# A change to a kernel

A Trainium2 kernel in Tile. Each change is traced through the code before it is run; then its result is given, and at the end why.

## The kernel

This version passes the check below.

~~~python
from contextlib import ExitStack
import concourse.bass as bass
import concourse.tile as tile
from concourse import mybir
from concourse.bass import ds
from concourse.masks import make_identity
from concourse._compat import with_exitstack
F32 = mybir.dt.float32
BF16 = mybir.dt.bfloat16
I32 = mybir.dt.int32
AF = mybir.ActivationFunctionType
ALU = mybir.AluOpType
ENG = mybir.EngineType
PSUM = bass.MemoryType.PSUM
DRAM = bass.MemoryType.DRAM
P = 128
C = 4
H = P // C
PAIR = 7
VIS = PAIR // 2 + 2
CHUNKS = 10
EPS = 1e-5
LEAD = 0x40000000
FAR = 1.0e6
def sort_plan(width):
    full = 1
    while full < width:
        full *= 2
    blocks = width // P
    def signs(a, n, s):
        if n == P:
            return {a // P: s} if a < width else {}
        h = n // 2
        if a + h >= width:
            return signs(a, h, s)
        return {**signs(a, h, -s), **signs(a + h, h, s)}
    block_sign = signs(0, full, 1)
    merges = []
    k = 8
    while (1 << (k - 7)) <= full:
        half = 1 << (k - 8)
        neg, keep = [], []
        for a in range(0, width, 2 * half):
            both = a + half < width
            (neg if both else keep).append((a, min(half, width - a)))
            if both:
                keep.append((a + half, min(half, width - a - half)))
        steps = []
        d = half
        while d >= 1:
            pairs, rest = [], []
            for a in range(0, width, 2 * d):
                n = max(0, min(d, width - a - d))
                if n:
                    pairs.append((a, a + d, n))
                if n < d and a + n < width:
                    rest.append((a + n, min(d - n, width - a - n)))
            steps.append((d, pairs, rest))
            d //= 2
        merges.append((k, half, neg, keep, steps))
        k += 1
    return blocks, block_sign, merges
def merged(ranges):
    out = []
    for a, n in ranges:
        if out:
            s, step, c, m = out[-1]
            if m == n and (c == 1 or a == s + step * c):
                out[-1] = (s, a - s if c == 1 else step, c + 1, m)
                continue
        out.append((a, 0, 1, n))
    return out
def view(t, r):
    a, step, c, n = r
    dims = [list(t.ap[0])] + ([[step, c]] if c > 1 else []) + [[1, n]]
    return bass.AP(tensor=t.tensor, offset=t.offset + a, ap=dims)
@with_exitstack
def kernel_body(
    ctx: ExitStack,
    tc: tile.TileContext,
    x: bass.AP,
    src: bass.AP,
    dst: bass.AP,
    w_l: bass.AP,
    b_l: bass.AP,
    w_r: bass.AP,
    w_self: bass.AP,
    b_self: bass.AP,
    w_neigh: bass.AP,
    b_neigh: bass.AP,
    gamma: bass.AP,
    beta: bass.AP,
    out: bass.AP,
):
    nc = tc.nc
    N, D = x.shape
    E = src.shape[0]
    NK = D // P
    NB = (N + P - 1) // P
    BITS = N.bit_length()
    NONE = (1 << BITS) - 1
    M = (E + P - 1) // P
    W = (M + P - 1) // P * P
    NW = (2 * M + PAIR - 1) // PAIR
    Q = (NW + 2 * C - 1) // (2 * C) * 2
    NP = N + P
    ctx.enter_context(tc.manual_schedule())
    const = ctx.enter_context(tc.tile_pool(name="const", bufs=1))
    dram = ctx.enter_context(tc.tile_pool(name="dram", bufs=1, space=DRAM))
    h_d = dram.tile([NP, D], F32, name="h_d")
    acc_d = dram.tile([NB * P, D + 1], F32, name="acc_d")
    iota = const.tile([P, P], F32, name="iota")
    nc.gpsimd.iota(iota, pattern=[[1, P]], base=0, channel_multiplier=0,
                   allow_small_or_imprecise_dtypes=True)
    ident = const.tile([P, P], F32, name="ident")
    make_identity(nc, ident)
    pidx = const.tile([P, 1], F32, name="pidx")
    nc.gpsimd.iota(pidx, pattern=[[0, 1]], base=0, channel_multiplier=1,
                   allow_small_or_imprecise_dtypes=True)
    slot = const.tile([P, 1], F32, name="slot")
    for c in range(C):
        nc.vector.tensor_scalar(slot[c * H:(c + 1) * H], pidx[c * H:(c + 1) * H], float(-H * c),
                                None, op0=ALU.add)
    ones = const.tile([P, P], F32, name="ones")
    nc.vector.memset(ones, 1.0)
    ones_b = const.tile([P, 1], BF16, name="ones_b")
    nc.vector.memset(ones_b, 1.0)
    eps = const.tile([P, 1], F32, name="eps")
    nc.vector.memset(eps, EPS)
    last, mid = [const.tile([P, P], F32, name=n) for n in ("last", "mid")]
    for t, row in ((last, P - 1), (mid, P // 2 - 1)):
        nc.vector.tensor_scalar(t, ones, pidx, None, op0=ALU.mult)
        nc.vector.tensor_scalar(t, t, float(row), None, op0=ALU.is_equal)
    def row_bcast(v, name):
        t = const.tile([P, D], F32, name=name)
        nc.scalar.dma_start(t, bass.AP(tensor=v.tensor, offset=v.offset, ap=[[0, P], [1, D]]))
        return t
    def load_weights(wa, wb, layer):
        pair = []
        for w, tag in ((wa, "wa"), (wb, "wb")):
            t = const.tile([P, NK, D], F32, name=f"{tag}{layer}")
            nc.scalar.dma_start(t, w.rearrange("(k p) o -> p k o", p=P))
            pair.append(t)
        return pair
    def both(o, a, b, op):
        nc.vector.scalar_tensor_tensor(o, a, 1.0, b, op0=ALU.mult, op1=op)
    blocks, block_sign, merges = sort_plan(W)
    sign0 = const.tile([P, W], F32, name="sign0")
    def make_signs(pool):
        def parity(t, n, name):
            u = pool.tile(list(t.shape), I32, name=name)
            for s in (4, 2, 1):
                nc.vector.tensor_scalar(u, t, s, None, op0=ALU.logical_shift_right)
                nc.vector.tensor_tensor(t, t, u, op=ALU.bitwise_xor)
            nc.vector.tensor_scalar(t, t, 1, None, op0=ALU.bitwise_and)
            f = u.bitcast(F32)
            nc.vector.tensor_copy(f, t)
            if n % 2:
                nc.vector.tensor_scalar(f, f, 2.0, -1.0, op0=ALU.mult, op1=ALU.add)
            else:
                nc.vector.tensor_scalar(f, f, -2.0, 1.0, op0=ALU.mult, op1=ALU.add)
            return f
        col = pool.tile([P, 1], I32, name="col")
        nc.gpsimd.iota(col, pattern=[[0, 1]], base=0, channel_multiplier=1)
        by_col = parity(col, 7, "pc")
        low = pool.tile([P, P], I32, name="low")
        nc.gpsimd.iota(low, pattern=[[1, P]], base=0, channel_multiplier=0)
        nc.vector.tensor_scalar(low, low, 1, None, op0=ALU.logical_shift_right)
        by_low = parity(low, 6, "pl")
        for b in range(blocks):
            nc.vector.tensor_scalar(sign0[:, b * P:(b + 1) * P], by_low, by_col,
                                    float(block_sign[b]), op0=ALU.mult, op1=ALU.mult)
    class Sorter:
        def __init__(self, key, val, layer, pool, ps):
            self.pool, self.ps, self.layer = pool, ps, layer
            self.key, self.val = key, val
            self.cur = None
            self.padded = const.tile([P, 1 + W], F32, name=f"node{layer}")
            self.node = self.padded[:, 1:]
            self.idx = const.tile([P, W], I32, name=f"idx{layer}")
            self.lo = const.tile([P, C * Q + 1], F32, name=f"lo{layer}")
            self.lo_i = const.tile([1, C * Q + 1], I32, name=f"lo_i{layer}")
            self.rel = const.tile([P, Q, VIS, C], F32, name=f"rel{layer}")
            self.flag = const.tile([1, 1], I32, name=f"flag{layer}")
        def fresh(self):
            return self.pool.tile([P, W], F32, name="srt", bufs=2)
        def load(self):
            a = self.pool.tile([P, W], I32, name="key_i")
            b = self.pool.tile([P, W], I32, name="val_i")
            full, rem = E // P, E % P
            for t, v, fill in ((a, self.key, NONE), (b, self.val, 0)):
                nc.vector.memset(t, fill)
                nc.sync.dma_start(t[:, :full], v[:full * P].rearrange("(p c) -> p c", p=P))
                if rem:
                    nc.sync.dma_start(t[:rem, full:full + 1],
                                      v[full * P:].rearrange("(p c) -> p c", c=1))
            nc.vector.tensor_scalar(a, a, BITS, LEAD, op0=ALU.logical_shift_left,
                                    op1=ALU.bitwise_or)
            nc.vector.tensor_tensor(a, a, b, op=ALU.bitwise_or)
            self.cur = self.fresh()
            nc.vector.tensor_tensor(self.cur, a.bitcast(F32), sign0, op=ALU.mult)
        def step(self, d, pairs, rest):
            old, new = self.cur, self.fresh()
            los = merged([(a, n) for a, b, n in pairs])
            his = merged([(b, n) for a, b, n in pairs])
            assert [r[1:] for r in los] == [r[1:] for r in his]
            for lo, hi in zip(los, his):
                A, B, X, Y = view(old, lo), view(old, hi), view(new, lo), view(new, hi)
                both(X, A, B, ALU.min)
                both(Y, A, B, ALU.max)
            for r in merged(rest):
                nc.vector.tensor_copy(view(new, r), view(old, r))
            self.cur = new
        def low_steps(self, k):
            d = 1 << (min(k, 7) - 1)
            while d >= 1:
                yield False, lambda d=d: self.step(
                    d, [(a, a + d, d) for a in range(0, W, 2 * d)], [])
                d //= 2
        def turn(self, neg, keep):
            p = self.ps.tile([P, 2 * D], F32, name="turn")
            for b in range(blocks):
                nc.tensor.transpose(p[:, b * P:(b + 1) * P], self.cur[:, b * P:(b + 1) * P], ident)
            new = self.fresh()
            if neg:
                for (eng, scale), ranges in ((("act", -1.0), neg), (("dve", 1.0), keep)):
                    for r in merged(ranges):
                        if eng == "act":
                            nc.scalar.mul(view(new, r), view(p, r), scale)
                        else:
                            nc.vector.tensor_copy(view(new, r), view(p, r))
            else:
                nc.scalar.copy(new[:, :D], p[:, :D])
                nc.vector.tensor_copy(new[:, D:W], p[:, D:W])
            self.cur = new
        def runs(self):
            yield False, self.load
            for k in range(1, 8):
                yield from self.low_steps(k)
                if k < 7:
                    yield False, lambda k=k: self.flip(k)
            for k, half, neg, keep, steps in merges:
                yield True, lambda neg=neg, keep=keep: self.turn(neg, keep)
                for st in steps:
                    yield False, lambda st=st: self.step(*st)
                yield True, lambda: self.turn(None, None)
                yield from self.low_steps(k)
            def end():
                self.turn(None, None)
                self.unpack()
            yield True, end
        def flip(self, k):
            v = self.cur.rearrange("p (c s) -> p c s", s=2 << k)[:, :, :1 << k]
            nc.vector.tensor_scalar(v, v, -1.0, None, op0=ALU.mult)
        def as_given(self):
            full = M - 1
            ints, f32 = [], []
            for i, (v, fill, skip) in enumerate(((self.key, NONE, 0), (self.val, 0, 0),
                                                 (self.key, NONE, 1))):
                t = self.pool.tile([P, blocks, P], I32, name=("key_i", "val_i", "next_i")[i])
                nc.vector.memset(t[:, full // P:, :], fill)
                eng = nc.sync
                a = full // P
                if a:
                    eng.dma_start(t[:, :a, :], v[skip:skip + a * P * P]
                                  .rearrange("(b p c) -> p b c", p=P, c=P))
                b = full % P
                if b:
                    eng.dma_start(t[:b, a, :], v[skip + a * P * P:skip + full * P]
                                  .rearrange("(p c) -> p c", c=P))
                r = E - full * P - skip
                if r:
                    eng.dma_start(t[b:b + 1, a, :r], v[skip + full * P:E].unsqueeze(0))
                ints.append(t)
                if i < 2:
                    f = self.pool.tile([P, blocks, P], F32, name="srt", bufs=2)
                    nc.vector.tensor_copy(f, t)
                    f32.append(f)
            for f, o in zip(f32, (self.node, self.idx)):
                p = self.ps.tile([P, 2 * D], F32, name="turn")
                for b in range(blocks):
                    nc.tensor.transpose(p[:, b * P:(b + 1) * P], f[:, b, :], ident)
                nc.scalar.copy(o[:, :D], p[:, :D])
                nc.vector.tensor_copy(o[:, D:W], p[:, D:W])
            nxt = ints[2]
            nc.vector.tensor_tensor(nxt, ints[0], nxt, op=ALU.is_gt)
            worst = self.pool.tile([P, 1], F32, name="worst")
            nc.vector.tensor_reduce(worst, nxt.rearrange("p b c -> p (b c)"),
                                    axis=mybir.AxisListType.X, op=ALU.max)
            p = self.ps.tile([P, 2 * D], F32, name="turn")
            nc.tensor.matmul(p[:1, :1], worst, ones[:, :1], start=True, stop=True)
            self.mixed = const.tile([1, 1], I32, name=f"mixed{self.layer}")
            nc.vector.tensor_copy(self.mixed, p[:1, :1])
        def unpack(self):
            k = self.cur.bitcast(I32)
            nc.vector.tensor_scalar(self.idx, k, NONE, None, op0=ALU.bitwise_and)
            n = self.pool.tile([P, W], I32, name="key_i")
            nc.vector.tensor_scalar(n, k, BITS, NONE, op0=ALU.logical_shift_right,
                                    op1=ALU.bitwise_and)
            nc.vector.tensor_copy(self.node, n)
        def place(self):
            lo, pad = self.lo, self.padded
            nc.vector.memset(pad[:, 0:1], float(NONE))
            ends = self.ps.tile([P, 2 * D], F32, name="turn")
            ne, no = (NW + 1) // 2, NW // 2
            half = PAIR // 2 + 1
            for a, sel, off, n in ((0, last, 0, ne), (D // 2, mid, half, no),
                                   (D, last, PAIR - 1, ne - 1), (D + D // 2, last, half - 1, no)):
                nc.tensor.matmul(ends[:, a:a + n], sel, bass.AP(
                    tensor=pad.tensor, offset=pad.offset + off,
                    ap=[list(pad.ap[0]), [PAIR, n]]), start=True, stop=True)
            nc.vector.memset(lo, float(N))
            nc.vector.tensor_copy(view(lo, (0, 2, ne, 1)), ends[:, :ne].unsqueeze(2))
            nc.vector.tensor_copy(view(lo, (1, 2, no, 1)),
                                  ends[:, D // 2:D // 2 + no].unsqueeze(2))
            nc.vector.memset(lo[:, 0:1], 0.0)
            nc.vector.tensor_copy(self.lo_i, lo[:1, :])
            bad = self.pool.tile([1, 2 * NW + C], F32, name="bad")
            nc.vector.memset(bad, 0.0)
            nc.vector.tensor_tensor(bad[:, :NW], lo[:1, 1:NW + 1], lo[:1, :NW], op=ALU.subtract)
            nc.vector.tensor_scalar(bad[:, :NW], bad[:, :NW], float(H), None, op0=ALU.is_gt)
            one = lo[:1, :]
            nc.vector.tensor_tensor(bad[:, NW:NW + ne - 1].unsqueeze(2),
                                    view(one, (2, 2, ne - 1, 1)),
                                    ends[:1, D:D + ne - 1].unsqueeze(2), op=ALU.is_equal)
            nc.vector.tensor_tensor(bad[:, NW + ne - 1:2 * NW - 1].unsqueeze(2),
                                    view(one, (1, 2, no, 1)),
                                    ends[:1, D + D // 2:D + D // 2 + no].unsqueeze(2),
                                    op=ALU.is_equal)
            for i, e in enumerate([Q * c for c in range(1, C)] + [NW]):
                t = bad[:, 2 * NW - 1 + i:2 * NW + i]
                nc.vector.tensor_tensor(t, lo[:1, e:e + 1], lo[:1, e - 2:e - 1], op=ALU.subtract)
                nc.vector.tensor_scalar(t, t, float(H), None, op0=ALU.is_lt)
            nbad = self.pool.tile([1, 1], F32, name="nbad")
            nc.vector.tensor_reduce(nbad, bad, axis=mybir.AxisListType.X, op=ALU.add)
            nc.vector.tensor_copy(self.flag, nbad)
            for c in range(C):
                for i, off in ((0, 0), (1, half)):
                    nodes = bass.AP(tensor=pad.tensor, offset=pad.offset + PAIR * Q // 2 * c + off,
                                    ap=[list(pad.ap[0]), [PAIR, Q // 2], [1, VIS]])
                    rel = self.rel.rearrange("p (q i) v c -> p q i v c", i=2)[:, :, i, :, c]
                    first = view(lo, (c * Q + i, 2, Q // 2, 1))
                    nc.vector.tensor_tensor(rel, nodes, first.to_broadcast([P, Q // 2, VIS]),
                                            op=ALU.subtract)
    def drain(runs):
        for _, trace in runs:
            trace()
    def layer_norm(y, v, nr, work):
        stats = work.tile([P, nc.vector.BN_STATS_DIM], F32, name="stats")
        nc.vector.bn_stats(stats[:nr], v)
        mv = work.tile([P, nc.vector.BN_AGGR_DIM], F32, name="mv")
        nc.vector.bn_aggr(mv[:nr], stats[:nr])
        rstd = work.tile([P, 1], F32, name="rstd")
        nc.scalar.activation(rstd[:nr], mv[:nr, 1:2], AF.Sqrt, bias=eps[:nr])
        nc.vector.reciprocal(rstd[:nr], rstd[:nr])
        nc.vector.tensor_scalar(y, v, mv[:nr, 0:1], rstd[:nr], op0=ALU.subtract, op1=ALU.mult)
    biases = {}
    def finish0(nr, po, own, some, work):
        po = po[:nr]
        nc.vector.scalar_tensor_tensor(po, biases["bl"][:nr], some[:nr], po,
                                       op0=ALU.mult, op1=ALU.add)
        v = work.tile([P, D], F32, name="v", bufs=1)
        both(v[:nr], po, own[:nr], ALU.add)
        y = work.tile([P, D], F32, name="y")
        layer_norm(y[:nr], v[:nr], nr, work)
        return y
    def finish1(nr, po, own, some, work):
        po = po[:nr]
        nc.vector.scalar_tensor_tensor(po, biases["bn"][:nr], some[:nr], po,
                                       op0=ALU.mult, op1=ALU.add)
        both(po, po, biases["bs"][:nr], ALU.add)
        nc.vector.scalar_tensor_tensor(po, po, 0.0, own[:nr], op0=ALU.max, op1=ALU.add)
        layer_norm(po, po, nr, work)
        both(po, po, biases["ga"][:nr], ALU.mult)
        both(po, po, biases["be"][:nr], ALU.add)
        y = work.tile([P, D], F32, name="y")
        both(y[:nr], po, own[:nr], ALU.add)
        layer_norm(y[:nr], y[:nr], nr, work)
        return y
    def inverse(deg, nr, work):
        inv = work.tile([P, 1], F32, name="inv")
        nc.vector.tensor_scalar(inv[:nr], deg, 1.0, None, op0=ALU.max)
        nc.vector.reciprocal(inv[:nr], inv[:nr])
        some = work.tile([P, 1], F32, name="some")
        nc.vector.tensor_scalar(some[:nr], deg, 1.0, None, op0=ALU.min)
        return inv, some
    def transposed(v, nr, name, work, ps):
        p = ps.tile([P, NK, P], F32, name="tp")
        for k in range(NK):
            nc.tensor.transpose(p[:, k, :nr], v[:nr, k * P:(k + 1) * P], ident[:nr, :nr])
        t = work.tile([P, NK, P], F32, name=name)
        nc.scalar.copy(t[:, :, :nr], p[:, :, :nr])
        return t
    def project(po, aT, w, nr, first, end):
        for k in range(NK):
            nc.tensor.matmul(po[:nr], aT[:, k, :nr], w[:, k, :],
                             start=first and k == 0, stop=end and k == NK - 1)
    def grouped(s, table, w_n, w_s, layer, finish, dest, other):
        with tc.tile_pool(name=f"g{layer}", bufs=2) as work, tc.tile_pool(
            name=f"gp{layer}", bufs=1, space=PSUM
        ) as ps:
            chunks, hots, state = {}, {}, {}
            cols = ps.tile([P, H], F32, name="cols")
            nc.vector.tensor_copy(cols, iota[:, :H])
            def windows(g):
                return [c for c in range(C) if c * Q + g < NW]
            def own_tiles(g):
                half = PAIR // 2 + 1
                return range(g // 2 * PAIR + (half if g % 2 else 0),
                             g // 2 * PAIR + (PAIR if g % 2 else half))
            def gather(t, m):
                nc.gpsimd.indirect_dma_start(
                    out=t, out_offset=None, in_=table,
                    in_offset=bass.IndirectOffsetOnAxis(ap=s.idx[:, m:m + 1], axis=0))
            def fetch(g):
                for t in ([-1] if g == 0 else []) + list(own_tiles(g)):
                    rows = work.tile([P, C, D], F32, name="rows", bufs=CHUNKS)
                    chunks[t] = {}
                    for c in windows(g):
                        m = c * (Q // 2 * PAIR) + t
                        if 0 <= m < M:
                            gather(rows[:, c, :], m)
                            chunks[t][c] = rows[:, c, :]
            def visit_tiles(g):
                t = own_tiles(g)
                return range(t.start - 1, t.stop)
            def match(g):
                hot = work.tile([P, VIS * C, H], F32, name="hot")
                n = len(visit_tiles(g)) * C
                both(hot[:, :n], s.rel[:, g].rearrange("p v c -> p (v c)")[:, :n].unsqueeze(2)
                     .to_broadcast([P, n, H]),
                     cols.unsqueeze(1).to_broadcast([P, n, H]), ALU.is_equal)
                hots[g] = hot
            def shrink(g):
                hb = work.tile([P, VIS * C, H], BF16, name="hotb", bufs=1)
                n = len(visit_tiles(g)) * C
                nc.scalar.copy(hb[:, :n], hots[g][:, :n])
                hots[g] = (hots[g], hb)
            def start(w, t):
                return nc.values_load(
                    s.lo_i[:1, w:w + 1], engines=[ENG.SP], min_val=0, max_val=t.shape[0] - H,
                    skip_runtime_bounds_check_because="the windows hold: N - H at most, or N "
                    "in a table of N + 128")
            def slots(g, beyond):
                n = H * len(windows(g))
                r = work.tile([P, 1], F32, name="r")
                for c in windows(g):
                    a, w = H * c, c * Q + g
                    nc.vector.tensor_scalar(r[a:a + H], slot[a:a + H], s.lo[a:a + H, w:w + 1],
                                            None, op0=ALU.add)
                    if beyond:
                        far = work.tile([P, 1], F32, name="far")
                        nc.vector.tensor_scalar(far[a:a + H], r[a:a + H],
                                                s.lo[a:a + H, w + 1:w + 2], FAR,
                                                op0=ALU.is_ge, op1=ALU.mult)
                        both(r[a:a + H], r[a:a + H], far[a:a + H], ALU.add)
                if not beyond:
                    nc.vector.tensor_scalar(r[:n], r[:n], float(N - 1), None, op0=ALU.min)
                i = work.tile([P, 1], I32, name="ri")
                nc.vector.tensor_copy(i[:n], r[:n])
                return i
            def begin(g):
                n = H * len(windows(g))
                own = work.tile([P, D], F32, name="own", bufs=3)
                state[g] = {"nr": n, "own": own}
                if g == (NW - 1) % Q and table.shape[0] < NP:
                    nc.gpsimd.indirect_dma_start(
                        out=own[:n], out_offset=None, in_=table,
                        in_offset=bass.IndirectOffsetOnAxis(ap=slots(g, False)[:n, :1], axis=0))
                    return
                for c in windows(g):
                    nc.sync.dma_start(own[H * c:H * (c + 1)],
                                      table[ds(start(c * Q + g, table), H), :])
            def visits(g, some):
                if "agg" not in state[g]:
                    state[g]["agg"] = ps.tile([P, D], F32, name="agg", bufs=2)
                agg, hot = state[g]["agg"], hots[g][0]
                for v, t in list(enumerate(visit_tiles(g)))[some]:
                    for c in windows(g):
                        ts = [u for u in visit_tiles(g) if c in chunks[u]]
                        if t in ts:
                            nc.tensor.matmul(agg[H * c:H * (c + 1), :], hot[:, C * v + c, :],
                                             chunks[t][c], start=t == ts[0], stop=t == ts[-1])
            def count(g):
                st, hb = state[g], hots[g][1]
                nr = st["nr"]
                deg = ps.tile([P, 1], F32, name="deg")
                n = len(visit_tiles(g))
                for v in range(n):
                    nc.tensor.matmul(deg[:nr],
                                     hb[:, C * v:C * v + nr // H, :].rearrange("p c h -> p (c h)"),
                                     ones_b, start=(v == 0), stop=(v == n - 1))
                st["inv"], st["some"] = inverse(deg[:nr], nr, work)
            def average(g):
                st = state[g]
                nr = st["nr"]
                st["mean"] = work.tile([P, D], F32, name="mean")
                nc.scalar.mul(st["mean"][:nr], st["agg"][:nr], st["inv"][:nr])
            def turn(g, v):
                st = state[g]
                st[v + "T"] = transposed(st[v], st["nr"], v + "T", work, ps)
            def dense(g, v):
                st = state[g]
                if v == "own":
                    st["po"] = ps.tile([P, D], F32, name="po", bufs=1 + layer)
                project(st["po"], st[v + "T"], w_s if v == "own" else w_n, st["nr"],
                        v == "own", v == "mean")
            def store(g):
                st = state.pop(g)
                nr = st["nr"]
                y = finish(nr, st["po"], st["own"], st["some"], work)
                if g in (Q - 1, (NW - 1) % Q):
                    nc.gpsimd.indirect_dma_start(
                        out=dest,
                        out_offset=bass.IndirectOffsetOnAxis(ap=slots(g, True)[:nr, :1], axis=0),
                        in_=y[:nr], in_offset=None, bounds_check=N - 1, oob_is_err=False)
                    return
                put = []
                for c in windows(g):
                    put.append(nc.sync.dma_start(dest[ds(start(c * Q + g, dest), H), :],
                                                 y[H * c:H * (c + 1)]))
                    for p in put[:-1]:
                        tc.declare_no_dep(put[-1].ins, p.ins, reason="the windows hold: H rows "
                                          "from a window end before the next part of the nodes")
            runs = list(other)
            def more(count, tensor):
                while runs and count and runs[0][0] == tensor:
                    runs.pop(0)[1]()
                    count -= 1
            match(0)
            shrink(0)
            fetch(0)
            begin(0)
            for g in range(Q + 1):
                if g + 1 < Q:
                    fetch(g + 1)
                    match(g + 1)
                    begin(g + 1)
                if g < Q:
                    visits(g, slice(0, 2))
                if g:
                    turn(g - 1, "mean")
                    dense(g - 1, "own")
                if g < Q:
                    visits(g, slice(2, 3))
                if g:
                    dense(g - 1, "mean")
                if g < Q:
                    turn(g, "own")
                    visits(g, slice(3, None))
                    count(g)
                    average(g)
                if g:
                    store(g - 1)
                more(1, True)
                if g + 1 < Q:
                    shrink(g + 1)
                more(5, False)
            drain(runs)
    def plain(s, table, w_n, w_s, layer, finish, dest):
        with tc.tile_pool(name=f"p{layer}", bufs=1) as work, tc.tile_pool(
            name=f"pp{layer}", bufs=1, space=PSUM
        ) as ps:
            zero = work.tile([P, D + 1], F32, name="zero")
            nc.vector.memset(zero, 0.0)
            for b in range(NB):
                nc.sync.dma_start(acc_d[b * P:(b + 1) * P, :], zero)
            tri = work.tile([P, P], F32, name="tri")
            nc.vector.tensor_scalar(tri, iota, pidx, None, op0=ALU.is_gt)
            with tc.For_i(0, M, 1) as t:
                n = work.tile([P, 1], F32, name="n")
                nc.vector.tensor_copy(n, s.node[:, ds(t, 1)])
                i = work.tile([P, 1], I32, name="i")
                nc.vector.tensor_copy(i, s.idx[:, ds(t, 1)])
                rows = work.tile([P, D], F32, name="rows1")
                nc.gpsimd.indirect_dma_start(
                    out=rows, out_offset=None, in_=table,
                    in_offset=bass.IndirectOffsetOnAxis(ap=i[:, :1], axis=0))
                nb = work.tile([P, P], F32, name="nb")
                nc.vector.tensor_scalar(nb, ones, n, None, op0=ALU.mult)
                pt = ps.tile([P, P], F32, name="pt")
                nc.tensor.transpose(pt, nb, ident)
                same = work.tile([P, P], F32, name="same")
                nc.vector.tensor_scalar(same, pt, n, None, op0=ALU.is_equal)
                before = work.tile([P, P], F32, name="before")
                nc.vector.tensor_tensor(before, same, tri, op=ALU.mult)
                sums = ps.tile([P, 3 * D], F32, name="sums")
                nc.tensor.matmul(sums[:, :D], same, rows, start=True, stop=True)
                nc.tensor.matmul(sums[:, D:D + 1], same, ones[:, :1], start=True, stop=True)
                nc.tensor.matmul(sums[:, 2 * D:2 * D + 1], before, ones[:, :1],
                                 start=True, stop=True)
                a = work.tile([P, 1], F32, name="a")
                nc.vector.tensor_scalar(a, sums[:, 2 * D:2 * D + 1], 1.0, FAR, op0=ALU.min,
                                        op1=ALU.mult)
                nc.vector.tensor_tensor(a, a, n, op=ALU.add)
                ai = work.tile([P, 1], I32, name="ai")
                nc.vector.tensor_copy(ai, a)
                got = work.tile([P, D + 1], F32, name="got")
                nc.vector.memset(got, 0.0)
                nc.gpsimd.indirect_dma_start(
                    out=got, out_offset=None, in_=acc_d,
                    in_offset=bass.IndirectOffsetOnAxis(ap=ai[:, :1], axis=0),
                    bounds_check=N - 1, oob_is_err=False)
                nc.vector.tensor_tensor(got, got, sums[:, :D + 1], op=ALU.add)
                nc.gpsimd.indirect_dma_start(
                    out=acc_d, out_offset=bass.IndirectOffsetOnAxis(ap=ai[:, :1], axis=0),
                    in_=got, in_offset=None, bounds_check=N - 1, oob_is_err=False)
        with tc.tile_pool(name=f"q{layer}", bufs=1) as work, tc.tile_pool(
            name=f"qp{layer}", bufs=1, space=PSUM
        ) as ps:
            for b in range(NB):
                nr = min(P, N - b * P)
                agg = work.tile([P, D + 1], F32, name="agg")
                nc.sync.dma_start(agg, acc_d[b * P:(b + 1) * P, :])
                own = work.tile([P, D], F32, name="own")
                nc.sync.dma_start(own[:nr], table[b * P:b * P + nr, :])
                inv, some = inverse(agg[:nr, D:D + 1], nr, work)
                mean = work.tile([P, D], F32, name="mean")
                nc.scalar.mul(mean[:nr], agg[:nr, :D], inv[:nr])
                ownT = transposed(own, nr, "ownT", work, ps)
                meanT = transposed(mean, nr, "meanT", work, ps)
                po = ps.tile([P, D], F32, name="po")
                project(po, ownT, w_s, nr, True, False)
                project(po, meanT, w_n, nr, False, True)
                y = finish(nr, po, own, some, work)
                nc.sync.dma_start(dest[b * P:b * P + nr, :], y[:nr])
    spool = ctx.enter_context(tc.tile_pool(name="sort", bufs=1))
    sort_banks = ExitStack()
    sps = sort_banks.enter_context(tc.tile_pool(name="sortp", bufs=1, space=PSUM))
    s0 = Sorter(dst, src, 0, spool, sps)
    s0.as_given()
    biases["bl"] = row_bcast(b_l, "bl_t")
    w0 = load_weights(w_l, w_r, 0)
    mixed = nc.values_load(s0.mixed[:1, :1], min_val=0, max_val=P)
    with tc.If(mixed > 0):
        make_signs(spool)
        drain(s0.runs())
    s0.place()
    tail = spool.tile([P, H], F32, name="tail")
    nc.vector.memset(tail, 0.0)
    nc.sync.dma_start(h_d[N:, :].rearrange("p (a b) -> p a b", b=H),
                      tail.unsqueeze(1).to_broadcast([P, D // H, H]))
    w1 = load_weights(w_neigh, w_self, 1)
    for v, name in ((b_self, "bs"), (b_neigh, "bn"), (gamma, "ga"), (beta, "be")):
        biases[name] = row_bcast(v, name)
    s1 = Sorter(src, dst, 1, spool, sps)
    def sort_and_place(s):
        yield False, lambda: make_signs(spool)
        yield from s.runs()
        yield True, s.place
    f0 = nc.values_load(s0.flag[:1, :1], min_val=0, max_val=2 * NW + C)
    with tc.If(f0 == 0) as cmp:
        grouped(s0, x, *w0, 0, finish0, h_d, sort_and_place(s1))
    with cmp.Else():
        drain(sort_and_place(s1))
        plain(s0, x, *w0, 0, finish0, h_d)
    sort_banks.close()
    f1 = nc.values_load(s1.flag[:1, :1], min_val=0, max_val=2 * NW + C)
    with tc.If(f1 == 0) as cmp:
        grouped(s1, h_d, *w1, 1, finish1, out, iter(()))
    with cmp.Else():
        plain(s1, h_d, *w1, 1, finish1, out)
_INS = ['x', 'src', 'dst', 'L0_gnn_W_l', 'L0_gnn_b_l', 'L0_gnn_W_r', 'L1_gnn_W_self',
        'L1_gnn_b_self', 'L1_gnn_W_neigh', 'L1_gnn_b_neigh', 'L1_gnn_ln_gamma', 'L1_gnn_ln_beta']
_TRANSPOSED = {'L0_gnn_W_l', 'L0_gnn_W_r', 'L1_gnn_W_self', 'L1_gnn_W_neigh'}
def kernel(**inputs):
    import numpy as _np
    import concourse.bacc as _bacc
    import concourse.tile as _tile
    from concourse import mybir as _mybir
    from concourse.bass_utils import run_bass_kernel_spmd as _run
    nc = _bacc.Bacc("TRN2", target_bir_lowering=False, num_devices=1)
    arrays, args = {}, []
    for name in _INS:
        a = _np.asarray(inputs[name])
        a = _np.ascontiguousarray(a.T if name in _TRANSPOSED else a)
        arrays[f"in_{name}_dram"] = a
        args.append(nc.dram_tensor(f"in_{name}_dram", a.shape, _mybir.dt.from_np(a.dtype), kind="ExternalInput").ap())
    n, d = inputs['x'].shape
    out = nc.dram_tensor("out_0_dram", (n, d), _mybir.dt.float32, kind="ExternalOutput").ap()
    with _tile.TileContext(nc) as tc:
        kernel_body(tc, *args, out)
    r = _run(nc, [arrays], core_ids=[0])
    return r.results[0]["out_0_dram"]
~~~

## The check

Each version is built for the chip and then run in the instruction-level simulator with its race detector on. The run must end, and the outputs must be finite and agree with the reference within bounds. A version can fail by a data race, a semaphore race, a deadlock, NaN or inf, wrong values, a read of memory that it has not written, or a refusal by the build. The simulator fills memory that was never written with NaN and refuses most reads of bytes that still belong to an earlier tile. Tile gives a tile its slot at its first write; tiles of one tag take their slots in the order in which the code first writes them, while other ready work may be reordered; a deadlock over slots is found when the kernel is built.

## Change 1, to the kernel above

~~~diff
--- before.py
+++ after.py
@@ -101,8 +101,7 @@
     NONE = (1 << BITS) - 1
     M = (E + P - 1) // P
     W = (M + P - 1) // P * P
-    NW = (2 * M + PAIR - 1) // PAIR
-    Q = (NW + 2 * C - 1) // (2 * C) * 2
+    LOOP = NONE + 1
     NP = N + P
     ctx.enter_context(tc.manual_schedule())
     const = ctx.enter_context(tc.tile_pool(name="const", bufs=1))
@@ -171,8 +170,12 @@
             nc.vector.tensor_scalar(sign0[:, b * P:(b + 1) * P], by_low, by_col,
                                     float(block_sign[b]), op0=ALU.mult, op1=ALU.mult)
     class Sorter:
-        def __init__(self, key, val, layer, pool, ps):
-            self.pool, self.ps, self.layer = pool, ps, layer
+        def __init__(self, key, val, layer, pool, ps, loops):
+            self.pool, self.ps, self.layer, self.loops = pool, ps, layer, loops
+            self.M = M if not loops else (E - N + P - 1) // P
+            self.NW = (2 * self.M + PAIR - 1) // PAIR
+            self.Q = (self.NW + 2 * C - 1) // (2 * C) * 2
+            Q = self.Q
             self.key, self.val = key, val
             self.cur = None
             self.padded = const.tile([P, 1 + W], F32, name=f"node{layer}")
@@ -182,18 +185,28 @@
             self.lo_i = const.tile([1, C * Q + 1], I32, name=f"lo_i{layer}")
             self.rel = const.tile([P, Q, VIS, C], F32, name=f"rel{layer}")
             self.flag = const.tile([1, 1], I32, name=f"flag{layer}")
+            if loops:
+                a = (E - N) // P
+                self.row = pool.tile([P, M - a], F32, name="row")
+                nc.gpsimd.iota(self.row, pattern=[[P, M - a]], base=a * P - (E - N) + LOOP,
+                               channel_multiplier=1, allow_small_or_imprecise_dtypes=True)
         def fresh(self):
             return self.pool.tile([P, W], F32, name="srt", bufs=2)
         def load(self):
             a = self.pool.tile([P, W], I32, name="key_i")
             b = self.pool.tile([P, W], I32, name="val_i")
             full, rem = E // P, E % P
-            for t, v, fill in ((a, self.key, NONE), (b, self.val, 0)):
+            for t, v, fill in ((a, self.key, NONE), (b, self.val, NONE if self.loops else 0)):
                 nc.vector.memset(t, fill)
                 nc.sync.dma_start(t[:, :full], v[:full * P].rearrange("(p c) -> p c", p=P))
                 if rem:
                     nc.sync.dma_start(t[:rem, full:full + 1],
                                       v[full * P:].rearrange("(p c) -> p c", c=1))
+            if self.loops:
+                same = self.pool.tile([P, W], I32, name="next_i")
+                nc.vector.tensor_tensor(same, a, b, op=ALU.is_equal)
+                nc.vector.tensor_scalar(same, same, 2 * BITS, None, op0=ALU.logical_shift_left)
+                nc.vector.tensor_tensor(b, b, same, op=ALU.bitwise_or)
             nc.vector.tensor_scalar(a, a, BITS, LEAD, op0=ALU.logical_shift_left,
                                     op1=ALU.bitwise_or)
             nc.vector.tensor_tensor(a, a, b, op=ALU.bitwise_or)
@@ -295,12 +308,31 @@
             k = self.cur.bitcast(I32)
             nc.vector.tensor_scalar(self.idx, k, NONE, None, op0=ALU.bitwise_and)
             n = self.pool.tile([P, W], I32, name="key_i")
-            nc.vector.tensor_scalar(n, k, BITS, NONE, op0=ALU.logical_shift_right,
-                                    op1=ALU.bitwise_and)
+            nc.vector.tensor_scalar(n, k, BITS, NONE | (LOOP if self.loops else 0),
+                                    op0=ALU.logical_shift_right, op1=ALU.bitwise_and)
             nc.vector.tensor_copy(self.node, n)
+            if self.loops:
+                nc.vector.tensor_scalar(self.idx, self.idx, N - 1, None, op0=ALU.min)
+        def each_has_a_loop(self, bad):
+            row, a = self.row, M - self.row.shape[1]
+            found = self.pool.tile([P, 2], F32, name="found")
+            both(row, row, self.node[:, a:M], ALU.is_equal)
+            nc.vector.tensor_reduce(found[:, 0:1], row, axis=mybir.AxisListType.X, op=ALU.add)
+            loop = self.fresh()
+            nc.vector.tensor_scalar(loop, self.node, float(LOOP), None, op0=ALU.is_ge)
+            nc.vector.tensor_reduce(found[:, 1:2], loop, axis=mybir.AxisListType.X, op=ALU.add)
+            p = self.ps.tile([P, 2 * D], F32, name="turn")
+            nc.tensor.matmul(p[:1, :2], ones[:, :1], found, start=True, stop=True)
+            nc.vector.tensor_scalar(bad, p[:1, :2], float(-N), None, op0=ALU.add)
+            nc.vector.tensor_scalar(bad[:, 1:2], bad[:, 1:2], float(E - W * P), None, op0=ALU.add)
+            nc.vector.tensor_scalar(bad, bad, 0.0, None, op0=ALU.not_equal)
         def place(self):
-            lo, pad = self.lo, self.padded
+            lo, pad, Q, NW = self.lo, self.padded, self.Q, self.NW
             nc.vector.memset(pad[:, 0:1], float(NONE))
+            bad = self.pool.tile([1, 2 * NW + C + 2], F32, name="bad")
+            nc.vector.memset(bad, 0.0)
+            if self.loops:
+                self.each_has_a_loop(bad[:, 2 * NW + C:])
             ends = self.ps.tile([P, 2 * D], F32, name="turn")
             ne, no = (NW + 1) // 2, NW // 2
             half = PAIR // 2 + 1
@@ -315,8 +347,6 @@
                                   ends[:, D // 2:D // 2 + no].unsqueeze(2))
             nc.vector.memset(lo[:, 0:1], 0.0)
             nc.vector.tensor_copy(self.lo_i, lo[:1, :])
-            bad = self.pool.tile([1, 2 * NW + C], F32, name="bad")
-            nc.vector.memset(bad, 0.0)
             nc.vector.tensor_tensor(bad[:, :NW], lo[:1, 1:NW + 1], lo[:1, :NW], op=ALU.subtract)
             nc.vector.tensor_scalar(bad[:, :NW], bad[:, :NW], float(H), None, op0=ALU.is_gt)
             one = lo[:1, :]
@@ -366,9 +396,12 @@
         return y
     def finish1(nr, po, own, some, work):
         po = po[:nr]
-        nc.vector.scalar_tensor_tensor(po, biases["bn"][:nr], some[:nr], po,
-                                       op0=ALU.mult, op1=ALU.add)
-        both(po, po, biases["bs"][:nr], ALU.add)
+        if some is None:
+            both(po, po, biases["bs + bn"][:nr], ALU.add)
+        else:
+            nc.vector.scalar_tensor_tensor(po, biases["bn"][:nr], some[:nr], po,
+                                           op0=ALU.mult, op1=ALU.add)
+            both(po, po, biases["bs"][:nr], ALU.add)
         nc.vector.scalar_tensor_tensor(po, po, 0.0, own[:nr], op0=ALU.max, op1=ALU.add)
         layer_norm(po, po, nr, work)
         both(po, po, biases["ga"][:nr], ALU.mult)
@@ -377,8 +410,12 @@
         both(y[:nr], po, own[:nr], ALU.add)
         layer_norm(y[:nr], y[:nr], nr, work)
         return y
-    def inverse(deg, nr, work):
+    def inverse(deg, nr, work, loops=False):
         inv = work.tile([P, 1], F32, name="inv")
+        if loops:
+            nc.vector.tensor_scalar(inv[:nr], deg, 1.0, None, op0=ALU.add)
+            nc.vector.reciprocal(inv[:nr], inv[:nr])
+            return inv, None
         nc.vector.tensor_scalar(inv[:nr], deg, 1.0, None, op0=ALU.max)
         nc.vector.reciprocal(inv[:nr], inv[:nr])
         some = work.tile([P, 1], F32, name="some")
@@ -399,9 +436,13 @@
         with tc.tile_pool(name=f"g{layer}", bufs=2) as work, tc.tile_pool(
             name=f"gp{layer}", bufs=1, space=PSUM
         ) as ps:
+            M, NW, Q = s.M, s.NW, s.Q
             chunks, hots, state = {}, {}, {}
             cols = ps.tile([P, H], F32, name="cols")
             nc.vector.tensor_copy(cols, iota[:, :H])
+            if s.loops:
+                biases["bs + bn"] = biases["bs"]
+                both(biases["bs"], biases["bs"], biases["bn"], ALU.add)
             def windows(g):
                 return [c for c in range(C) if c * Q + g < NW]
             def own_tiles(g):
@@ -490,10 +531,12 @@
                     nc.tensor.matmul(deg[:nr],
                                      hb[:, C * v:C * v + nr // H, :].rearrange("p c h -> p (c h)"),
                                      ones_b, start=(v == 0), stop=(v == n - 1))
-                st["inv"], st["some"] = inverse(deg[:nr], nr, work)
+                st["inv"], st["some"] = inverse(deg[:nr], nr, work, s.loops)
             def average(g):
                 st = state[g]
                 nr = st["nr"]
+                if s.loops:
+                    both(st["agg"][:nr], st["agg"][:nr], st["own"][:nr], ALU.add)
                 st["mean"] = work.tile([P, D], F32, name="mean")
                 nc.scalar.mul(st["mean"][:nr], st["agg"][:nr], st["inv"][:nr])
             def turn(g, v):
@@ -570,6 +613,11 @@
             with tc.For_i(0, M, 1) as t:
                 n = work.tile([P, 1], F32, name="n")
                 nc.vector.tensor_copy(n, s.node[:, ds(t, 1)])
+                if s.loops:
+                    loop = work.tile([P, 1], F32, name="loop")
+                    nc.vector.tensor_scalar(loop, n, float(LOOP), float(-LOOP), op0=ALU.is_ge,
+                                            op1=ALU.mult)
+                    nc.vector.tensor_tensor(n, n, loop, op=ALU.add)
                 i = work.tile([P, 1], I32, name="i")
                 nc.vector.tensor_copy(i, s.idx[:, ds(t, 1)])
                 rows = work.tile([P, D], F32, name="rows1")
@@ -627,7 +675,7 @@
     spool = ctx.enter_context(tc.tile_pool(name="sort", bufs=1))
     sort_banks = ExitStack()
     sps = sort_banks.enter_context(tc.tile_pool(name="sortp", bufs=1, space=PSUM))
-    s0 = Sorter(dst, src, 0, spool, sps)
+    s0 = Sorter(dst, src, 0, spool, sps, False)
     s0.as_given()
     biases["bl"] = row_bcast(b_l, "bl_t")
     w0 = load_weights(w_l, w_r, 0)
@@ -643,19 +691,19 @@
     w1 = load_weights(w_neigh, w_self, 1)
     for v, name in ((b_self, "bs"), (b_neigh, "bn"), (gamma, "ga"), (beta, "be")):
         biases[name] = row_bcast(v, name)
-    s1 = Sorter(src, dst, 1, spool, sps)
+    s1 = Sorter(src, dst, 1, spool, sps, True)
     def sort_and_place(s):
         yield False, lambda: make_signs(spool)
         yield from s.runs()
         yield True, s.place
-    f0 = nc.values_load(s0.flag[:1, :1], min_val=0, max_val=2 * NW + C)
+    f0 = nc.values_load(s0.flag[:1, :1], min_val=0, max_val=2 * s0.NW + C)
     with tc.If(f0 == 0) as cmp:
         grouped(s0, x, *w0, 0, finish0, h_d, sort_and_place(s1))
     with cmp.Else():
         drain(sort_and_place(s1))
         plain(s0, x, *w0, 0, finish0, h_d)
     sort_banks.close()
-    f1 = nc.values_load(s1.flag[:1, :1], min_val=0, max_val=2 * NW + C)
+    f1 = nc.values_load(s1.flag[:1, :1], min_val=0, max_val=2 * s1.NW + C + 2)
     with tc.If(f1 == 0) as cmp:
         grouped(s1, h_d, *w1, 1, finish1, out, iter(()))
     with cmp.Else():
~~~

### Trace

1. Hunks in order.
- Globals: `NW`, `Q` leave `kernel_body`; `LOOP = NONE + 1` enters.
- `Sorter.__init__`: per-sorter `M`, `NW`, `Q`; shapes of `lo`, `lo_i`, `rel`; for loops a new tile `row` `[P, M - a]` in pool `sort`, written by `iota`.
- `load`: fill NONE for values; `same` (tag `next_i`) puts a bit at `2 * BITS`.
- `unpack`: mask widened by LOOP, `idx` clamped to N - 1.
- `each_has_a_loop`: tiles `found`, `srt`, PSUM `turn`; two new bad flags.
- `place`: local `Q`, `NW`; `bad` moved earlier, two wider.
- `finish1`, `inverse`: variants without `some`.
- `grouped`: local `M, NW, Q`; `bs` summed with `bn` in place; `average` adds `own` into `agg`.
- `plain`: subtracts LOOP from flagged nodes.
- Callers: `loops` False for s0, True for s1; new `max_val`.

2. Names. Does anything still read the removed `NW`, `Q`? `__init__` sets `Q = self.Q`; `place` unpacks `lo, pad, Q, NW`; `grouped` assigns `M, NW, Q = s.M, s.NW, s.Q` before its nested functions run, so `windows`, `fetch`, `begin`, `store` close over them. `plain` and `as_given` read only the outer `M`. The callers use `s0.NW`, `s1.NW`. Closed.

3. Key bits. N is not printed; take N = 4096, so BITS = 13, NONE = 8191, LOOP = 8192. The key sits in bits 13 to 25, the value in 0 to 12, the loop bit at 26, LEAD at 30. The largest pattern is padding: 0x40000000 + 0x04000000 + 0x03ffffff = 0x47ffffff, a finite float. BITS = 14 gives 0x5fffffff, still finite. BITS = 15 would collide with LEAD. But W columns must fit `turn` (2 * D floats); at D = 256, E is at most 65536, and windows of 448 edges for at most 32 nodes need mean degree near 14, so a graph using the grouped path has N below about 4700. The bit is safe for such sizes.

4. Does the equality produce an integer 1? `same` is I32, like `nxt` in `as_given`, and the operands are below 2^24, where the Trainium skill calls the Vector engine's fp32 arithmetic exact. The following shift and OR work on raw bits. Padding has key = value = NONE, so it is flagged too and sorts last. Order after the sort: E - N plain edges by key, N loops by node, then padding.

5. `unpack`: `k >> 13` leaves LEAD at bit 17; mask 16383 removes it. A loop of node i gives 8192 + i; padding gives 16383. The new `min` takes an integer N - 1 on an I32 tile; operands are small, so the arithmetic is exact. It brings padding index 8191 to N - 1, inside x and h_d. How the builder encodes an integer immediate for `min` is not printed; the plain reading is its numeric value.

6. `row`: at column a + j, partition p, the value is rank - (E - N) + LOOP, with rank = (a + j) * P + p. Rank E - N gives LOOP + 0, rank E - 1 gives LOOP + N - 1. Earlier ranks give 8192 - k with k up to 127, never a node below 4096; later ranks give LOOP + N and up, not 16383 in M columns. Matches equal N exactly when every node has one loop in place. Column 1 counts N + W * P - E; adding -N and then E - W * P gives 0. Extra loops make it nonzero and send the kernel to `plain`.

7. Is `row` consumed twice? It is overwritten in `both(row, row, ...)`, and s1's `place` is traced in both arms of `f0 == 0`, but only one arm runs. `iota` writes it before the branch; `unpack` writes all W columns of `node` before the read. Closed.

8. Slots. `turn` is used by the loop count, read into `bad`, then retaken by `ends`; no later reader of the former exists. `loop` takes `srt` after `unpack` has read `cur`. `next_i` is free of `as_given` by then. `bad` is zeroed over its full width first; the tail `bad[:, 2 * NW + C:]` is exactly two columns. For s0 that tail stays zero, so the older `max_val` holds.

9. Windows with the smaller M. Take M = 500, E - N = 64000: NW = 143, Q = 36. The last window starts at rank 142 * 448 = 63616, tile 497, so `ts` is not empty. Tiles at 500 and above are not gathered and `visits` filters by `chunks`; `count` still includes them, but their nodes are at least LOOP, and `node - lo` misses 0 to 31. Could `lo[NW - 1]` land on a loop? When the remainder is small it can; then `lo[1:] - lo[:-1] > H` sets a flag and `plain` runs. Reads of `pad` reach no further than with the larger Q.

10. `average`: `both(agg, agg, own)` has one PSUM and one SBUF input, legal for VectorE under the Trainium skill's PSUM page, which allows at most one PSUM tensor input and 4-byte writes. `agg` is complete after `visits(g, slice(3, None))`; `own` was loaded by `begin(g)` and lives until `store(g)`, so no lifetime grows. Are `own` rows the same nodes as `agg` rows? Both use lo[w] + slot. Beyond N, h_d has the zeroed tail. The PE write of the next `agg` in that slot is ordered by Tile's tracking.

11. Mean: (agg + own) / (deg + 1) equals the mean with one loop per node, which the flags guarantee. Degree is at least 1, so `some` would be 1 and `bs + bn` is right. Does the in-place sum corrupt `plain`? It stands inside the layer 1 arm of `f1 == 0`; the other arm reads the unmodified `bs`, and layer 0 uses `bl`.

12. `plain`: flagged n becomes n - 8192; padding becomes 8191, above the bound N - 1 and dropped. In the column where edges turn to loops a node may recur apart, but `same` compares all pairs and `tri` picks the first. It loops over the outer M, so all E edges count. Correct either way.

13. Space: `row` holds about N / P + 1 floats, `found` two; `lo` and `rel` of layer 1 do not grow. No PSUM tag is added. The total cannot be formed.

14. Forecast: no fault was found. The riskiest new access is `own` added into `agg`; `begin(g)` writes it first and `state.pop` in `store` ends its life. Residual risk lies in the immediate of `min` and the unseen N and E. The version should pass.

Verdict before the run: it passes the check (chance of passing: 84 in 100).

### Result

The version passed the check.

## Why change 1 passed

A near version deadlocked:

~~~text
DeadlockException: Deadlock detected!
Tile rows_8734 (needed by I-8737, InstDMACopy from kernel.py::451) is waiting for a slot of tag 'rows' (without tag= or offset=, a tile's tag is its name) of pool 'g0' (bufs=10); all of that tag's slots are held by rows_8231, rows_8361, rows_8374, rows_8387, rows_8555, rows_8568, rows_8581, rows_8594, rows_8708, rows_8721.
Tile turn_8525 (needed by I-8526, InstMatmult from kernel.py::323) is waiting for a slot of tag 'turn' (without tag= or offset=, a tile's tag is its name) of pool 'sortp' (bufs=1); all of that tag's slots are held by turn_8505.
[cut]
~~~

From that version to this one:

~~~diff
--- before.py
+++ after.py
@@ -186,4 +186,9 @@
             self.rel = const.tile([P, Q, VIS, C], F32, name=f"rel{layer}")
             self.flag = const.tile([1, 1], I32, name=f"flag{layer}")
+            if loops:
+                a = (E - N) // P
+                self.row = pool.tile([P, M - a], F32, name="row")
+                nc.gpsimd.iota(self.row, pattern=[[P, M - a]], base=a * P - (E - N) + LOOP,
+                               channel_multiplier=1, allow_small_or_imprecise_dtypes=True)
         def fresh(self):
             return self.pool.tile([P, W], F32, name="srt", bufs=2)
@@ -310,8 +315,5 @@
                 nc.vector.tensor_scalar(self.idx, self.idx, N - 1, None, op0=ALU.min)
         def each_has_a_loop(self, bad):
-            a, n = (E - N) // P, M - (E - N) // P
-            row = self.pool.tile([P, n], F32, name="row")
-            nc.gpsimd.iota(row, pattern=[[P, n]], base=a * P - (E - N) + LOOP,
-                           channel_multiplier=1, allow_small_or_imprecise_dtypes=True)
+            row, a = self.row, M - self.row.shape[1]
             found = self.pool.tile([P, 2], F32, name="found")
             both(row, row, self.node[:, a:M], ALU.is_equal)
@@ -328,4 +330,8 @@
             lo, pad, Q, NW = self.lo, self.padded, self.Q, self.NW
             nc.vector.memset(pad[:, 0:1], float(NONE))
+            bad = self.pool.tile([1, 2 * NW + C + 2], F32, name="bad")
+            nc.vector.memset(bad, 0.0)
+            if self.loops:
+                self.each_has_a_loop(bad[:, 2 * NW + C:])
             ends = self.ps.tile([P, 2 * D], F32, name="turn")
             ne, no = (NW + 1) // 2, NW // 2
@@ -342,8 +348,4 @@
             nc.vector.memset(lo[:, 0:1], 0.0)
             nc.vector.tensor_copy(self.lo_i, lo[:1, :])
-            bad = self.pool.tile([1, 2 * NW + C + 2], F32, name="bad")
-            nc.vector.memset(bad, 0.0)
-            if self.loops:
-                self.each_has_a_loop(bad[:, 2 * NW + C:])
             nc.vector.tensor_tensor(bad[:, :NW], lo[:1, 1:NW + 1], lo[:1, :NW], op=ALU.subtract)
             nc.vector.tensor_scalar(bad[:, :NW], bad[:, :NW], float(H), None, op0=ALU.is_gt)
~~~

The easiest break was the single `turn` slot of pool `sortp` (`bufs=1`). `place` keeps `ends` in it from the four matmuls until the two `is_equal` instructions that read `ends[:1, D:...]`. `each_has_a_loop` needs a `turn` tile of its own for its count.

The passing code calls `self.each_has_a_loop(bad[:, 2 * NW + C:])` before `ends` is first written. The count's last reader, `tensor_scalar(bad, p[:1, :2], ...)`, is therefore traced before `ends` needs the slot.

The near version made the call after `lo_i` was copied. Its matmul needed the slot while `ends` still had those reads ahead, and they stood behind the read of the new tile in VectorE's code order. The message says `turn_8525` (I-8526, `InstMatmult`) waits for the slot held by `turn_8505`; that `turn_8505` is `ends` is read from the code.

The `rows` wait is likely a consequence: matmuls that would free the ten held `rows` tiles stand behind the stuck one on TensorE.

The rule, from the message and the code: under `tc.manual_schedule()`, with one slot per tag, a tile cannot be first written while an earlier one has readers that come after it in an engine's order. Moving the call and `bad` removes the cycle; moving the `iota` does not touch that slot.

On a chip. No chip run of this version is shown, and a pass in the simulator leaves that open.

The trace in hindsight. The forecast was right. Step 8 decided it: `turn` is "read into `bad`, then retaken by `ends`", with no later reader of the former. That is the order the near version lacked, though step 14 ranked `own` added into `agg` as the riskier access. Recounted: ranks up to 65536 at W = 512, `NW` = 143, `Q` = 36, 142 * 448 = 63616 and 0x47ffffff all hold. Steps 3 and 5 rested on an assumed N, and step 5 on an unprinted encoding of the `min` immediate; the pass covers the tested inputs only, and the grouped path gathers only columns below `s.M`, so it need not have read a clamped padding index. The `plain` arm of step 12 is not shown to have run.

To carry over. When a helper that takes a tile of a `bufs=1` tag is called inside a routine holding a tile of that tag, check that the holder's last reader comes before the call, or that the call comes before the holder's first write.
